# A change to a kernel

A Trainium2 kernel in Tile for eight cores. Each change is traced through the code before it is run; then its result is given, and at the end why.

## The inputs

From the reference program:

~~~python
kernel_name = 'mk_macaron_d2_jaxref_r8_7416b0'
~~~

The reference program's inputs, by name, type and shape, before any split over the cores:

~~~text
L0_attn_x: bfloat16 [4, 1024, 128]
L0_attn_Wq: bfloat16 [128, 128]
L0_attn_bq: bfloat16 [128]
L0_attn_Wk: bfloat16 [128, 128]
L0_attn_bk: bfloat16 [128]
L0_attn_Wv: bfloat16 [128, 128]
L0_attn_bv: bfloat16 [128]
L0_attn_Wo: bfloat16 [128, 128]
L0_attn_bo: bfloat16 [128]
L0_attn_projection: bfloat16 [16, 32, 8]
L0_ffn_expert_sel: bfloat16 [32, 128]
L0_ffn_keys: bfloat16 [32, 128, 64]
L0_ffn_values: bfloat16 [32, 64, 128]
L1_attn_P_q: bfloat16 [16, 128, 64]
L1_attn_P_k: bfloat16 [16, 128, 64]
L1_attn_P_v: bfloat16 [16, 128, 64]
L1_attn_P_o: bfloat16 [16, 128, 64]
L1_ffn_Wg: bfloat16 [128, 8]
L1_ffn_W1: bfloat16 [8, 128, 512]
L1_ffn_b1: bfloat16 [8, 512]
L1_ffn_W2: bfloat16 [8, 512, 128]
L1_ffn_b2: bfloat16 [8, 128]
~~~

## The kernel

This version passes the check below. Parts that the changes do not touch are left out, as marked.

~~~python
import numpy as np
import concourse.bass as bass
import concourse.tile as tile
from concourse import mybir
from concourse.libnrt import PhysicalAddress, get_dma_mask_from_physical, logical_to_physical_core_id
F32 = mybir.dt.float32
F16 = mybir.dt.float16
BF = mybir.dt.bfloat16
ALU = mybir.AluOpType
AF = mybir.ActivationFunctionType
AX = mybir.AxisListType
GROUPS = [list(range(8))]
PAIRS = [[0, 1], [2, 3], [4, 5], [6, 7]]
STOP = 99
def input_shard_spec():
    return {"L0_attn_x": (("core_a", "core_b"), None, None)}
def _tables():
    p = np.arange(128)
    f16 = np.zeros((128, 580), np.float16)
    f16[:, 0:128] = np.eye(128)
    f16[:, 128:256] = p[:, None] < p[None, :]
    f16[:, 256:384] = p[:, None] <= p[None, :]
# ... lines 23 to 47 left out
def kernel(tc, ins, outs):
    nc = tc.nc
    V, S, P, T = nc.vector, nc.scalar, nc.gpsimd, nc.tensor
# ... lines 51 to 61 left out
    with st:
        cp = st.enter_context(tc.sbuf_pool(name="const", bufs=1))
        wk = st.enter_context(tc.sbuf_pool(name="work", bufs=2))
        hp = st.enter_context(tc.sbuf_pool(name="hid", bufs=6))
        def ct(shape, dt, name):
            return cp.tile(shape, dt, name=name)
# ... lines 68 to 77 left out
        ident = c16[:, 0:128]
        LT = c16[:, 128:256]
        bm = c16[:, 384:388]
        hsel = c16[:, 388:452]
        AT = c16[:, 452:580]
# ... lines 83 to 109 left out
        b2 = ct([8, 128], BF, "b2")
# ... lines 111 to 125 left out
        w1r = wk.tile([128, 8, 512], BF, name="d16", bufs=2)
# ... lines 127 to 146 left out
        P.affine_select(out=cmask[:, 0:128], in_=cmask[:, 0:128], pattern=[[-1, 128]], compare_op=ALU.is_ge, fill=-1.0e30, base=0, channel_multiplier=1)
# ... lines 148 to 151 left out
        def prep_w1(e0, e1):
            for e in range(e0, e1):
                for h in range(2):
                    P.tensor_tensor(w1p[:, e, h * 256 : h * 256 + 256], w1[:, e, h * 256 : h * 256 + 256], w1r[:, e, h * 256 : h * 256 + 256], ALU.subtract)
            if e0 == 0:
                P.tensor_copy(b1f[:], b1[:])
            n = 16 * (e1 - e0)
            nc.sync.dma_start(out=w1p[0:1, e0:e1, :].rearrange("o e f -> o (e f)"), in_=b1f[16 * e0 : 16 * e1, :])
        x = ct([128, 4, 128], F32, "xres")
        xin2 = xin[:].rearrange("p (j a) d -> p j a d", a=2)
        mm = T.matmul
        E = mybir.EngineType
        def warm(bank, n):
            for _ in range(n):
                mm(bank, lhsT=tenth[:], rhs=tenth[:].unsqueeze(1).to_broadcast([128, 4, 128]), start=True, stop=True, skip_group_check=True)
        class LN:
            def __init__(self, update=None):
                self.st = wk.tile([128, 4, 6], F32, name="bnst")
                self.mv = wk.tile([128, 4, 2], F32, name="bnmv")
                self.ve = wk.tile([128, 4], F32, name="ve")
                self.rs = wk.tile([128, 4], F32, name="rs")
                if update is None:
                    return
                for h in (0, 2):
                    update(h)
# ... lines 177 to 185 left out
                self.rstd(2)
            def half(self, h, update):
                for j in (h, h + 1):
                    update(j)
                    self.stats(j)
                for j in (h, h + 1):
                    self.aggr(j)
                self.rstd(h)
            def stats(self, j):
                V.bn_stats(self.st[:, j, :], x[:, j, :])
            def aggr(self, j):
                V.bn_aggr(self.mv[:, j, :], self.st[:, j, :])
            def rstd(self, q):
                V.tensor_scalar(self.ve[:, q : q + 2], self.mv[:, q : q + 2, 1], 1e-5, None, ALU.add)
                P.tensor_tensor(self.rs[:, q : q + 2], self.ve[:, q : q + 2], mhalf[:, 0:2], ALU.pow)
        junk = ct([128, 1], F32, "junk")
        def table(func, ln=None):
            S.activation(junk[:], mhalf[:, 0:1] if ln is None else ln.mv[:, 3, 1:2], func, scale=0.0)
        class Transposed:
            def __init__(self, ps, fill, one=False, tag="sm"):
                self.ps, self.fill, self.tag = ps, fill, tag
                self.xn = wk.tile([128, 4, 128], F16, name="xn")
                if one:
                    P.memset(self.xn[:, :, 0:1], 1.0)
                self.xnT = wk.tile([128, 512], F16, name="xnT")
            def half(self, hh):
                pt = self.ps.tile([128, 2, 128], F16, name=self.tag, bufs=2 if self.tag == "sm" else 1)
                for j in (2 * hh, 2 * hh + 1):
                    self.fill(self.xn[:, j, :], j)
                    T.transpose(pt[:, j - 2 * hh, :], self.xn[:, j, :], ident)
                (V.tensor_copy if hh else S.copy)(self.xnT[:, hh * 256 : hh * 256 + 256], pt[:].rearrange("p a b -> p (a b)"))
        def transposed(ps, fill, one=False, tag="sm"):
            t = Transposed(ps, fill, one, tag)
            t.half(0)
            t.half(1)
            return t.xnT
        def normalized(ln, one):
            f = 1 if one else 0
            return lambda o, j: V.tensor_scalar(o[:, f:], x[:, j, f:], ln.mv[:, j, 0:1], ln.rs[:, j : j + 1], ALU.subtract, ALU.mult)
        def layernorm_T(ps, ln, one=False, tag="sm"):
            return transposed(ps, normalized(ln, one), one, tag)
        outv = out[:, :, :].rearrange("b (j a p) d -> b a p j d", a=2, p=128)
        ob = ct([128, 4, 128], BF, "ob")
        fin = {}
        def finish(h):
            if not fin:
                every = wk.tile([128, 8, 512], BF, name="d16", bufs=2)
# ... lines 233 to 247 left out
            with tc.If(pid == 0):
                for r in range(8):
                    src = every[:, r] if r else ob[:, h : h + 2]
                    eng = (nc.sync, nc.scalar)[r % 2] if h else nc.sync
                    eng.dma_start(out=outv[r // 2, r % 2][:, h : h + 2], in_=src)
        eselT = ct([128, 32], F16, "eselT")
        kcol = keys[:].rearrange("d e f -> d (e f)").rearrange("d (p t) -> d t p", t=16)
        def prep_ffn(ps):
            pe = ps.tile([128, 32], BF, name="sm", bufs=2)
            T.transpose(pe[:], esel[:], identb[0:32, 0:32])
            V.tensor_copy(eselT[:], pe[:])
        def ffn0(ps, ln, mid, late):
            xcT = transposed(ps, lambda o, j: V.tensor_scalar(o, x[:, j, :], ln.mv[:, j, 0:1], None, ALU.subtract))
            rs = ln.rs
            rsb = rs[:].unsqueeze(2).to_broadcast([128, 4, 32])
            lg = ps.tile([128, 4, 32], F32, name="sm", bufs=2)
            for j in range(4):
                mm(lg[:, j, :], lhsT=xcT[:, j * 128 : (j + 1) * 128], rhs=eselT[:], start=True, stop=True, skip_group_check=True)
            hs = {}
            def up(t):
                ph = ps.tile([128, 512], F32, name="ph", bufs=4)
                mm(ph[:], lhsT=kcol[:, t, :], rhs=xcT[:], start=True, stop=True)
                r = hp.tile([128, 512], F16, name="r", bufs=16)
                S.activation(r[:], ph[:], AF.Relu)
                hs[t] = r
            up(0)
            up(1)
            lgs = wk.tile([128, 4, 32], F32, name="lgs")
            V.tensor_tensor(lgs[:], lg[:], rsb, ALU.mult)
            th = wk.tile([128, 4, 32], F32, name="th")
            S.activation(th[:], lgs[:], AF.Tanh, scale=0.5)
            mx = wk.tile([128, 4, 8], F32, name="mx")
            msk = wk.tile([128, 4, 32], F32, name="msk")
            gt = wk.tile([128, 4, 128], F16, name="gt")
            gp = ps.tile([128, 4, 128], F16, name="sm", bufs=2)
# ... lines 283 to 301 left out
            g16 = wk.tile([128, 512], F16, name="g16")
            V.tensor_copy(g16[:], gp[:].rearrange("p a b -> p (a b)"))
            y = ps.tile([128, 4, 128], F32, name="y", bufs=1)
            pool_t = (3, 8)
            hh_ = {}
            def gate(t):
                hh_[t] = hp.tile([128, 512], F16, name="h", bufs=8)
                (P if t in pool_t else V).tensor_tensor(hh_[t][:], hs[t][:], g16[:], ALU.mult)
            order = [0, 1, 2, 4, 5, 6, 3, 7, 9, 10, 8, 11, 12, 13, 14, 15]
            def down(k):
                t = order[k]
                for j in range(4):
                    mm(y[:, j, :], lhsT=hh_[t][:, j * 128 : (j + 1) * 128], rhs=vals[:, t, :], start=(k == 0 and j == 0), stop=(k == 15), skip_group_check=True)
# ... lines 315 to 329 left out
            warm(ps.tile([128, 512], F32, name="ph", bufs=4)[:], 8)
# ... lines 331 to 337 left out
        def prep_attn0_pool():
            P.memset(pexp[:], 0.0)
            for g in range(4):
                P.tensor_tensor(
                    pexp[:, g, g * 32 : (g + 1) * 32].rearrange("p (h d) -> p h d", h=4),
                    proj[:, g, :].unsqueeze(1).to_broadcast([128, 4, 8]),
                    bm.unsqueeze(2).to_broadcast([128, 4, 8]),
                    ALU.mult,
                )
        def prep_attn0(ps):
            pp = ps.tile([128, 4, 128], F16, name="ph", bufs=4)
            for g in range(4):
                T.transpose(pp[:, g, :], pexp[:, g, :], ident)
            pw = ps.tile([128, 2, 128], F32, name="pr", bufs=1)
            for i in range(2):
                mm(pw[:, i, :], lhsT=wqkv[:, i * 128 : (i + 1) * 128], rhs=AT, start=True, stop=True, skip_group_check=True)
            S.copy(wT[:, :, 1:128], pw[:, :, 1:128])
            S.copy(Pblk[:], pp[:].rearrange("p a b -> p (a b)"))
        def prep_attn0_late(ps):
            pz = ps.tile([128, 384], F32, name="pr", bufs=1)
            mm(pz[:], lhsT=AT, rhs=wqkv[:], start=True, stop=False)
            mm(pz[:], lhsT=ident[0:1, :], rhs=brow[0:1, 0:3, :], start=False, stop=True)
            for i, W in enumerate((WkP, WqP)):
                pm = ps.tile([128, 512], F32, name="ph", bufs=4)
                mm(pm[:], lhsT=wT[:, 1 - i, :], rhs=Pblk[:], start=True, stop=True)
                S.copy(W[:], pm[:])
            S.copy(wqkvp[:], pz[:])
        def attn0(ps, ln):
            xnT = layernorm_T(ps, ln, True)
            qk32 = wk.tile([128, 4, 256], F32, name="qsq", bufs=1)
            v1 = wk.tile([128, 4, 16, 9], BF, name="v1")
            P.memset(v1[:, :, :, 8:9], 1.0)
            ss = wk.tile([128, 4, 32], F32, name="ss")
            nrm = wk.tile([128, 4, 32], F32, name="nrm")
            rk = wk.tile([128, 4, 16], F32, name="rk")
            vk = wk.tile([128, 4, 16, 9], BF, name="vk")
            nq = wk.tile([128, 4, 16], F16, name="nq")
            kvp = ps.tile([128, 4, 36], F32, name="y", bufs=1)
            kf = []
            def sums(q):
                V.tensor_reduce(ss[:, q, 16:32], qk32[:, q, 128:256].rearrange("p j (h d) -> p j h d", d=8), AX.X, ALU.add)
                S.activation(nrm[:, q, 16:32], ss[:, q, 16:32], AF.Sqrt)
            def recip(q):
                V.tensor_scalar(nrm[:, q, 16:32], nrm[:, q, 16:32], 1e-8, None, ALU.add)
                V.reciprocal(rk[:, q], nrm[:, q, 16:32])
            def scale_v(i):
                V.tensor_tensor(vk[:, i], v1[:, i], rk[:, i, :].unsqueeze(2).to_broadcast([128, 16, 9]), ALU.mult)
            def kv(i):
                for g in range(4):
                    mm(kvp[:, g, :], lhsT=kf[i][:, g * 128 : (g + 1) * 128], rhs=vk[:, i, 4 * g : 4 * g + 4, :], start=(i == 0 and g == 0), stop=False, skip_group_check=True)
                mm(kvp[:].rearrange("p g c -> p (g c)"), lhsT=tenth[:], rhs=v1[:, i], start=False, stop=(i == 3), skip_group_check=True)
            def proj_qkv(j):
                xj = xnT[:, j * 128 : (j + 1) * 128]
                tag = "pr" if j == 2 else "sm"
                pq_ = ps.tile([128, 384], F32, name=tag, bufs=1 if j == 2 else 2)
                mm(pq_[:], lhsT=xj, rhs=wqkvp[:], start=True, stop=True)
                S.activation(qk32[:, j, :], pq_[:, 0:256], AF.Square)
                V.tensor_copy(v1[:, j, :, 0:8], pq_[:, 256:384].rearrange("p (h d) -> p h d", h=16))
            def proj_k(j):
                pk_ = ps.tile([128, 512], F32, name="ph", bufs=4)
                mm(pk_[:], lhsT=xnT[:, j * 128 : (j + 1) * 128], rhs=WkP[:], start=True, stop=True)
                kt = wk.tile([128, 512], F16, name="kf", bufs=4)
                kf.append((kt, pk_))
            def relu_k(j):
                kt, pk_ = kf[j]
                S.activation(kt[:], pk_[:], AF.Relu)
                kf[j] = kt
# ... lines 405 to 424 left out
            kvx = wk.tile([128, 4, 9], F32, name="kvx")
            for h in range(4):
                V.tensor_copy(kvx[32 * h : 32 * h + 32], kvp[32 * h : 32 * h + 32, :, 9 * h : 9 * h + 9])
            kva = wk.tile([128, 8, 36], F32, name="kva")
# ... lines 429 to 435 left out
            for g in range(4):
                pf = ps.tile([128, 512], F32, name="ph", bufs=4)
                mm(pf[:], lhsT=WqP[:, g * 128 : (g + 1) * 128], rhs=xnT[:], start=True, stop=True)
                q_ = wk.tile([128, 512], F16, name="kf", bufs=4)
# ... lines 440 to 443 left out
            pnT = ps.tile([16, 4, 128], F16, name="sm", bufs=2)
            for j in range(4):
                T.transpose(pnT[:, j, :], nq[:, j, :], ident)
            nqT = wk.tile([16, 512], F16, name="nqT")
            V.tensor_copy(nqT[:], pnT[:].rearrange("p a b -> p (a b)"))
            xb = wk.tile([128, 4, 128], F32, name="xb", bufs=1)
            P.tensor_tensor(xb[:], x[:], brow[:, 3, :].unsqueeze(1).to_broadcast([128, 4, 128]), ALU.add)
            prep_w1(4, 8)
            pg = ps.tile([128, 8], F32, name="pr", bufs=1)
# ... lines 453 to 461 left out
            kvs = wk.tile([128, 4, 9], F32, name="kvs")
            base = (pid // 2) * 2
            V.tensor_tensor(
                kvs[:].rearrange("p g c -> p (g c)"),
                kva[:, bass.ds(base, 1), :].rearrange("p a c -> p (a c)"),
                kva[:, bass.ds(base + 1, 1), :].rearrange("p a c -> p (a c)"),
                ALU.add,
            )
            kvb = wk.tile([128, 4, 4, 9], BF, name="kvb")
# ... lines 471 to 473 left out
            kss = ps.tile([16, 144], F32, name="sm", bufs=2)
            for g in range(4):
                mm(kss[:, 36 * g : 36 * g + 36], lhsT=hsel[:, g * 16 : g * 16 + 16], rhs=kvb[:, g].rearrange("p h c -> p (h c)"), start=True, stop=True, skip_group_check=True)
            ks = wk.tile([16, 144], F16, name="ks")
            V.tensor_copy(ks[:], kss[:])
            o4s = []
            for hh in range(2):
                op = ps.tile([128, 2, 144], F32, name="ph", bufs=4)
                for i in range(2):
                    js = slice((2 * hh + i) * 128, (2 * hh + i + 1) * 128)
                    for g in range(4):
                        mm(op[:, i, 36 * g : 36 * g + 36], lhsT=qp[g][:, js], rhs=kvb[:, g].rearrange("p h c -> p (h c)"), start=(g == 0 and i == 0), stop=False, skip_group_check=True)
                o4s.append(op)
            for hh in range(2):
                for i in range(2):
                    js = slice((2 * hh + i) * 128, (2 * hh + i + 1) * 128)
                    mm(o4s[hh][:, i, :], lhsT=nqT[:, js], rhs=ks[:], start=False, stop=True, skip_group_check=True)
            o4s = [o_[:].rearrange("p j (h c) -> p j h c", c=9) for o_ in o4s]
            den = wk.tile([128, 4, 16], F32, name="den")
            o16 = wk.tile([128, 4, 128], F16, name="o16")
            y = ps.tile([128, 4, 128], F32, name="y", bufs=1)
            pts = []
            for hh in range(2):
                q = slice(2 * hh, 2 * hh + 2)
                V.scalar_tensor_tensor(den[:, q], nrm[:, q, 0:16], 1e-6, o4s[hh][:, :, :, 8], ALU.mult, ALU.max)
            for hh in range(2):
                q = slice(2 * hh, 2 * hh + 2)
                V.reciprocal(den[:, q], den[:, q])
            for hh in range(2):
                pt = ps.tile([128, 2, 128], F16, name="sm", bufs=2)
                for j in (2 * hh, 2 * hh + 1):
                    V.tensor_tensor(o16[:, j].rearrange("p (h d) -> p h d", d=8), o4s[hh][:, j - 2 * hh, :, 0:8], den[:, j, :].unsqueeze(2).to_broadcast([128, 16, 8]), ALU.mult)
                    T.transpose(pt[:, j - 2 * hh, :], o16[:, j, :], ident)
                oT = wk.tile([128, 2, 128], F16, name="oT")
                S.copy(oT[:], pt[:])
                pts.append(oT)
            table(AF.Exp)
            for hh in range(2):
                for j in (2 * hh, 2 * hh + 1):
                    mm(y[:, j, :], lhsT=pts[hh][:, j - 2 * hh, :], rhs=wo[:], start=True, stop=True, skip_group_check=True)
            for s_ in range(2):
                for half in range(2):
                    prep_P(ps, "q", "k", M16, 8.0, s_, half, S, "ph", 4)
            warm(ps.tile([128, 512], F32, name="ph", bufs=4)[:], 6)
            return LN(lambda j: V.tensor_tensor(x[:, j, :], y[:, j, :], xb[:, j, :], ALU.add))
        def moe_up(hs, g, ps, xnT, tag, h=None, bufs=2):
            q, e = divmod(g, 8)
            ph = ps.tile([128, 1024], F32, name=tag, bufs=bufs)[:].rearrange("p (c t) -> p c t", c=4)
            for c in range(4):
                mm(ph[:, c, :], lhsT=w1p[:, e, c * 128 : (c + 1) * 128], rhs=xnT[:, q * 256 : q * 256 + 256], start=True, stop=True, skip_group_check=True)
            if h is None:
                h = hp.tile([128, 4, 256], F16, name="gh", bufs=8)[:]
            S.activation(h, ph, AF.Gelu)
            hs[g] = h
        def moe(ps, xnT, hs, end=None):
            last = end is None
            lgp = ps.tile([128, 4, 8], F32, name="sm", bufs=2)
            for j in range(4):
                mm(lgp[:, j, :], lhsT=xnT[:, j * 128 : (j + 1) * 128], rhs=wgp[:], start=True, stop=True, skip_group_check=True)
            lg = wk.tile([128, 4, 8], F32, name="mlg")
            V.tensor_copy(lg[:], lgp[:])
            m1v = wk.tile([128, 4, 1], F32, name="m1v")
            V.tensor_reduce(m1v[:, :, 0], lg[:], AX.X, ALU.max)
            m12 = wk.tile([128, 4, 16], F16, name="m12")
            b8 = [128, 4, 8]
            V.tensor_tensor(m12[:, :, 0:8], lg[:], m1v[:].to_broadcast(b8), ALU.is_equal)
            l2 = wk.tile([128, 4, 8], F32, name="l2")
            V.scalar_tensor_tensor(l2[:], m12[:, :, 0:8], -1.0e30, lg[:], ALU.mult, ALU.add)
            m2v = wk.tile([128, 4, 1], F32, name="m2v")
            V.tensor_reduce(m2v[:, :, 0], l2[:], AX.X, ALU.max)
            V.tensor_tensor(m12[:, :, 8:16], l2[:], m2v[:].to_broadcast(b8), ALU.is_equal)
            cps = ps.tile([16, 4], F32, name="sm", bufs=2)
            for j in range(4):
                mm(cps[:, j : j + 1], lhsT=m12[:, j, :], rhs=ones_c[:], start=True, stop=True, skip_group_check=True)
            cnt = wk.tile([16, 4], F32, name="cnt")
            V.tensor_copy(cnt[:], cps[:])
            call = wk.tile([16, 8, 4], F32, name="call")
            with tc.collective(replica_groups=GROUPS, shared_outs=[call[:]], sems=1) as cc:
                (recv,) = cc.sems
                cc.remote_dma_broadcast_einops(call[:], cnt[:], remote_sem=recv, repeat="R p f -> S p R f")
                cc.wait_inc(recv, 16, acquire=[call[:]])
            ex = wk.tile([128, 4, 9], F32, name="ex")
            V.tensor_tensor(ex[:, :, 0:8], lg[:], m1v[:].to_broadcast(b8), ALU.subtract)
            V.tensor_tensor(ex[:, :, 8:9], m2v[:], m1v[:], ALU.subtract)
            ee = wk.tile([128, 4, 9], F32, name="ee")
            tt = wk.tile([128, 4, 9], F32, name="tt")
            S.activation(tt[:], ex[:], AF.Tanh, scale=0.5)
            rt = wk.tile([128, 4, 9], F32, name="rt")
            V.tensor_scalar(rt[:], tt[:], -1.0, 1.0, ALU.mult, ALU.add)
            V.reciprocal(rt[:], rt[:])
            V.scalar_tensor_tensor(ee[:], tt[:], 1.0, rt[:], ALU.add, ALU.mult)
            se = wk.tile([128, 4, 1], F32, name="se")
            V.tensor_reduce(se[:, :, 0], ee[:, :, 0:8], AX.X, ALU.add)
            de = wk.tile([128, 4, 1], F32, name="de")
            V.scalar_tensor_tensor(de[:], se[:], 1e-9, ee[:, :, 8:9], ALU.mult, ALU.add)
            V.tensor_scalar(de[:], de[:], 1.0, 2.0, ALU.add, ALU.mult)
            g12 = wk.tile([128, 4, 2], F32, name="g12")
            V.reciprocal(g12[:, :, 0:1], de[:])
            V.tensor_tensor(g12[:, :, 1:2], g12[:, :, 0:1], ee[:, :, 8:9], ALU.mult)
            wm = wk.tile([128, 4, 2, 8], F32, name="wm")
            V.tensor_tensor(wm[:], m12[:].rearrange("p j (a e) -> p j a e", a=2), g12[:].unsqueeze(3).to_broadcast([128, 4, 2, 8]), ALU.mult)
            def weights():
                tmp = wk.tile([16, 4, 32], F32, name="ctmp")
                cf = call[:].rearrange("p r j -> p (r j)")
                V.tensor_tensor(tmp[:], per[:, 0:128].rearrange("p (j c) -> p j c", j=4), cf.unsqueeze(1).to_broadcast([16, 4, 32]), ALU.mult)
                off = wk.tile([16, 4], F32, name="coff")
                V.tensor_reduce(off[:], tmp[:], AX.X, ALU.add)
                tot = wk.tile([16, 1], F32, name="ctot")
                V.tensor_reduce(tot[:], cf, AX.X, ALU.add)
                r16 = wk.tile([16, 4, 16], F32, name="r16")
                t16 = wk.tile([16, 16], F32, name="t16")
                V.tensor_scalar(t16[:], per[:, 144:160], tot[:, 0:1], None, ALU.mult)
                for j in range(4):
                    V.scalar_tensor_tensor(r16[:, j, :], per[:, 128:144], off[:, j : j + 1], t16[:], ALU.mult, ALU.add)
                pos = ps.tile([128, 4, 16], F32, name="sm", bufs=2)
                mm(pos[:].rearrange("p a b -> p (a b)"), lhsT=LT, rhs=m12[:].rearrange("p a b -> p (a b)"), start=True, stop=False, skip_group_check=True)
                mm(pos[:].rearrange("p a b -> p (a b)"), lhsT=ones16[:], rhs=r16[:].rearrange("p a b -> p (a b)"), start=False, stop=True, skip_group_check=True)
                kw = wk.tile([128, 4, 16], F32, name="kw")
                V.scalar_tensor_tensor(kw[:], pos[:], 2048.0, wm[:].rearrange("p j a e -> p j (a e)"), ALU.is_lt, ALU.mult)
                wt = wk.tile([128, 4, 8], F32, name="wt")
                V.tensor_tensor(wt[:], kw[:, :, 0:8], kw[:, :, 8:16], ALU.add)
                return wt
            ln = LN()
            nxt = None if last else Transposed(ps, normalized(ln, False))
            def down(g, wt):
                q, e = divmod(g, 8)
                ye = ps.tile([128, 2, 128], F32, name="ye", bufs=2)
                for c in range(4):
                    for i in range(2):
                        mm(ye[:, i, :], lhsT=hs[g][:, c, i * 128 : (i + 1) * 128], rhs=w2[:, e, c, :], start=(c == 0 and i == 0), stop=(c == 3), skip_group_check=True)
                def upd(j, o=None):
                    V.scalar_tensor_tensor(x[:, j, :] if o is None else o, ye[:, j - 2 * q, :], wt[:, j, e : e + 1], x[:, j, :], ALU.mult, ALU.add)
                if e < 7:
                    upd(2 * q)
                    upd(2 * q + 1)
                elif last:
                    for j in (2 * q, 2 * q + 1):
                        upd(j, ob[:, j, :])
                else:
                    ln.half(2 * q, upd)
            more = {}
            def up(g):
                if last and g % 4 == 0:
                    more[0] = wk.tile([128, 4, 1024], F16, name="et", bufs=2)[:].rearrange("p k (c t) -> p k c t", c=4)
                moe_up(hs, g, ps, xnT, "ph", more[0][:, g % 4] if last else None)
            if last:
                for g in range(8, 12):
                    up(g)
            else:
                for g in range(3):
                    up(g)
            wt = weights()
            w16 = wk.tile([128, 4, 8], F16, name="w16")
            V.tensor_copy(w16[:], wt[:])
            pwT = ps.tile([8, 4, 128], F16, name="sm", bufs=2)
            for j in range(4):
                T.transpose(pwT[:, j, :], w16[:, j, :], ident)
            wT8 = wk.tile([8, 4, 128], F16, name="wT8")
            V.tensor_copy(wT8[:], pwT[:])
            pb2 = ps.tile([128, 4, 128], F32, name="sm", bufs=2)
            for j in range(4):
                mm(pb2[:, j, :], lhsT=wT8[:, j, :], rhs=b2[:], start=True, stop=True, skip_group_check=True)
            V.tensor_tensor(x[:], pb2[:], x[:], ALU.add)
            if last:
                for g in range(16):
                    if g < 4:
                        up(12 + g)
                    down(g, wt)
                return
            for g in range(3, 16):
                up(g)
                down(g - 3, wt)
                if g == 12:
                    nxt.half(0)
            return end(lambda g: down(g, wt), nxt, ln)
        M16 = ct([128, 16, 128], F16, "M16")
        W16 = ct([128, 16, 128], F16, "W16")
        dsc = nc.dram_tensor("dsc", [16, 512], F16)
        tr = {}
        def prep_T(ps, nm_, src, half, eng, tag, bufs):
            if half == 0:
                tr[nm_] = ct([128, 8, 128], BF, nm_ + "T")
            tp = ps.tile([128, 4, 128], BF, name=tag, bufs=bufs)
            for i in range(4):
                p_ = half * 4 + i
                T.transpose(tp[:, i, :], src[:, 2 * p_ : 2 * p_ + 2, :].rearrange("p a b -> p (a b)"), identb[:])
            eng(tr[nm_][:, half * 4 : half * 4 + 4, :], tp[:])
        def prep_P(ps, l_, r_, res, c_, s_, half, eng, tag, bufs):
            Mv = res[:].rearrange("d (p s) c -> d p s c", s=2)
            pm = ps.tile([128, 4, 128], F32, name=tag, bufs=bufs)
            for i in range(4):
                p_ = half * 4 + i
                mm(pm[:, i, :], lhsT=tr[l_][64 * s_ : 64 * s_ + 64, p_, :], rhs=tr[r_][64 * s_ : 64 * s_ + 64, p_, :], start=True, stop=True, skip_group_check=True)
            o = Mv[:, half * 4 : half * 4 + 4, s_, :]
            if eng is S:
                S.mul(o, pm[:], c_)
            else:
                V.tensor_scalar(o, pm[:], c_, None, ALU.mult)
        at = {}
        def exchange(q):
            c = slice(256 * q, 256 * q + 256)
            xnT, xo = at["xnT"], at["xo"]
            with tc.collective(replica_groups=GROUPS, shared_outs=[xo[:, c]], sems=1, stream="pair%d" % q) as cc:
                (recv,) = cc.sems
                for arm in tc.SwitchCoreId([mybir.EngineType.Pool], n=128):
                    me = arm.pa
                    peer = PhysicalAddress.from_phys(logical_to_physical_core_id(arm.logical ^ 1, arm.logical // 128))
                    cc.remote_dma(xo[:, c], xnT[:, c], remote_sem=recv, pid=peer.pnc, routing_id=peer.rid, dma_engine_mask=get_dma_mask_from_physical(me.phys, peer.phys))
                cc.wait_inc(recv, 16, acquire=[xo[:, c]])
        zs = {}
        adds = []
        ets = {}
        def zhead(ps, q, h, tag, bufs):
            xnT = at["xnT"]
            pz = ps.tile([128, 512], F32, name=tag, bufs=bufs)[:, 0:256]
            mm(pz, lhsT=M16[:, h, :], rhs=xnT[:, 256 * q : 256 * q + 256], start=True, stop=True)
            zt = wk.tile([128, 256], F16, name="zt", bufs=5)
            on_v = h % 2 == 0 or h == 15 if q else h % 3 < 2
            (V.tensor_copy if on_v else S.copy)(zt[:], pz)
            zs[q, h] = zt
        def rowtile(lg, o, h, j, et):
            w = 128 * (j + 1)
            big = j >= 2
            xnT, xo = at["xnT"], at["xo"]
            zj = zs[j // 2, h][:, (j % 2) * 128 : (j % 2) * 128 + 128]
            mm(lg[:, o - w : o], lhsT=zj, rhs=xnT[:, 0:w], start=True, stop=False, skip_group_check=True)
            mm(lg[:, o : o + w], lhsT=zj, rhs=xo[:, 0:w], start=big, stop=False, skip_group_check=True)
            if j == 0:
                mm(lg[:, o - 128 : o + 128], lhsT=identb[:], rhs=cmask[:], start=False, stop=True, skip_group_check=True)
            else:
                mm(lg[:, o - 128 : o], lhsT=identb[:], rhs=cmask[:, 0:128], start=False, stop=True, skip_group_check=True)
                mm(lg[:, o + w - 128 : o + w], lhsT=identb[:], rhs=cmask[:, 128:256], start=False, stop=True, skip_group_check=True)
            nm = wk.tile([128, 1], F32, name="nm", bufs=8)
            V.tensor_reduce(nm[:], lg[:, o - w : o + w], AX.X, ALU.max, negate=True)
            c = 512 if big else 256
            S.activation(et[:, c - w : c + w], lg[:, o - w : o + w], AF.Exp, bias=nm[:, 0:1], accum_out=at["SS"][:, h, j : j + 1])
        def diag(q, h, e2, split=False):
            dg = wk.tile([128, 2, 128], BF, name="dg", bufs=6)
            if split:
                for i in (1, 0):
                    P.tensor_tensor(dg[:, i], e2[:, i], identb[:], ALU.mult)
            else:
                P.tensor_tensor(dg[:], e2, identb[:].unsqueeze(1).to_broadcast([128, 2, 128]), ALU.mult)
            def add():
                dps = at["dps"]
                for i in (1, 0):
                    j = 2 * q + i
                    mm(dps[:, h, j : j + 1], lhsT=dg[:, i, :], rhs=ones_c[:], start=(q == 0 and h == 0 and i == 1), stop=True, skip_group_check=True)
            adds.append(add)
        def headA(ps, h, tag, ztag, zbufs):
            if h % 4 == 0:
                ets[0] = wk.tile([128, 4, 1024], BF, name="et", bufs=2)[:].rearrange("p k (s c) -> p (k s) c", s=2)
# ... lines 726 to 729 left out
            rowtile(ps.tile([128, 512], F32, name="t1", bufs=3) if tag == "t1" else ps.tile([128, 1024], F32, name=tag, bufs=2), 256, h, 1, et[:, s0 + 1])
            if "dps" in at and h >= 4:
                adds.pop(0)()
            rowtile(ps.tile([128, 512], F32, name="sm", bufs=2), 256, h, 0, et[:, s0])
# ... lines 734 to 736 left out
        def attn1_start(ps, down, nxt, ln):
            at["xnT"] = nxt.xnT
            at["xo"] = wk.tile([128, 512], F16, name="xo")
            at["SS"] = wk.tile([128, 16, 4], F32, name="SS")
            exchange(0)
            with tc.manual_schedule(engines={E.PE, E.Activation, E.DVE, E.Pool}):
# ... lines 743 to 745 left out
                down(14)
                zhead(ps, 0, 1, "sm", 2)
                down(15)
                headA(ps, 0, "ph", "sm", 2)
                nxt.half(1)
                for h in range(1, 4):
                    headA(ps, h, "ph", "sm", 2)
        def attn1(psX):
            exchange(1)
            xnT = at["xnT"]
            SS = at["SS"]
            dbank = psX.tile([128, 512], F32, name="dps", bufs=1)
            at["dps"] = dps = dbank[:, 0:64].rearrange("p (h j) -> p h j", j=4)
            y = [dbank[:, 64:320].rearrange("p (j d) -> p j d", j=2)]
            dd = wk.tile([128, 16, 4], F16, name="dd")
            sx = [hp.tile([128, 512], F16, name="r", bufs=16) for h in range(16)]
            d16 = [wk.tile([128, 16, 256], F16, name="d16", bufs=2) for q in range(2)]
            def ratio(q, h0, h1):
                rS = wk.tile([128, 16, 2], F32, name="rS")
                js = slice(2 * q, 2 * q + 2)
                V.reciprocal(rS[:, h0:h1], SS[:, h0:h1, js])
                V.tensor_tensor(dd[:, h0:h1, js], dps[:, h0:h1, js], rS[:, h0:h1], ALU.mult)
            def turn(q, h0, h1):
                pdT = ps.tile([16, 2, 128], F16, name="lgB", bufs=1)
                for i in range(2):
                    T.transpose(pdT[0 : h1 - h0, i, :], dd[:, h0:h1, 2 * q + i], ident)
                return pdT
            def turned(h0, h1, pdT):
                ddT = wk.tile([16, 256], F16, name="ddT")
                V.tensor_copy(ddT[0 : h1 - h0, :], pdT[0 : h1 - h0].rearrange("p a b -> p (a b)"))
                return ddT
            def spread(q, h0, h1, ddT):
                o = dsc[h0:h1, 256 * q : 256 * q + 256]
                nc.sync.dma_start(out=o, in_=ddT[0 : h1 - h0, :])
                for a_ in range(h0, h1, 8):
                    b_ = min(a_ + 8, h1)
                    nc.sync.dma_start(out=d16[q][:, a_:b_, :], in_=dsc[a_:b_, 256 * q : 256 * q + 256][None].partition_broadcast(128)[:, 0])
            def scale(q, h, eng):
                c = slice(256 * q, 256 * q + 256)
                eng.tensor_tensor(sx[h][:, c], d16[q][:, h, :], xnT[:, c], ALU.mult)
            ydone = [0, 0]
            def out_proj(q, upto):
                if len(y) <= q:
                    y.append(ps.tile([128, 2, 128], F32, name="lgB", bufs=1))
                for h in range(ydone[q], upto):
                    for i in range(2):
                        j = 2 * q + i
                        mm(y[q][:, i, :], lhsT=sx[h][:, j * 128 : (j + 1) * 128], rhs=W16[:, h, :], start=(q == 1 and h == 0 and i == 0), stop=(h == 15), skip_group_check=True)
                ydone[q] = upto
            ln = LN()
            upd = lambda j: V.tensor_tensor(x[:, j, :], y[j // 2][:, j % 2, :], x[:, j, :], ALU.add)
            cut = {8: (0, 7), 12: (7, 11)}
            def headB(h):
                if h % 2 == 0:
                    ets[1] = wk.tile([128, 4, 1024], BF, name="et", bufs=2)
                et = ets[1]
                s0 = 2 * (h % 2)
                lg = ps.tile([128, 1024], F32, name="lgA", bufs=3)
                rowtile(lg, 512, h, 3, et[:, s0 + 1])
                for _ in range(max(len(adds) - 1, 0) if h else 2):
                    adds.pop(0)()
                if h == 2:
                    ratio(0, 0, 16)
                if h in cut:
                    ratio(1, *cut[h])
                if h < 14:
                    zhead(ps, 1, h + 2, "lgB", 1)
                if h == 13:
                    upd(0)
                    upd(1)
                if h == 14:
                    ln.aggr(0)
                    ln.aggr(1)
                    ln.rstd(0)
                lg = ps.tile([128, 1024], F32, name="lgA", bufs=3)
                rowtile(lg, 512, h, 2, et[:, s0])
                if h == 2:
                    spread(0, 0, 16, turned(0, 16, turn(0, 0, 16)))
                if h in cut:
                    spread(1, *cut[h], turned(*cut[h], turn(1, *cut[h])))
                if h == 13:
                    ln.stats(0)
                    ln.stats(1)
                if 5 <= h < 13:
                    scale(0, 2 * (h - 5), P)
                    scale(0, 2 * (h - 5) + 1, P)
                if 13 <= h < 15:
                    for k_ in range(3):
                        scale(1, 3 * (h - 13) + k_, P)
                diag(1, h, et[:, s0 : s0 + 2, 384:512], h == 15)
                if 8 <= h < 13:
                    out_proj(0, (2, 6, 9, 12, 16)[h - 8])
                if h >= 13:
                    warm(ps.tile([128, 512], F32, name="lgB", bufs=1)[:], 2)
            hs = {}
            up = lambda g: moe_up(hs, g, ps, nxt.xnT, "lgA", None, 3)
            everything = {E.PE, E.Activation, E.DVE, E.Pool}
            with tc.psum_pool(name="psE", bufs=1, reuse_waits="tile") as ps:
                with tc.manual_schedule(engines=everything):
                    for h in range(4, 16):
                        headA(ps, h, "t1", "z", 2)
            with tc.psum_pool(name="psF", bufs=1, reuse_waits="tile") as ps, tc.manual_schedule(engines=everything):
                nxt = Transposed(ps, normalized(ln, True), True, "lgB")
                for h in range(16):
                    headB(h)
                table(AF.Gelu)
                while len(adds) > 1:
                    adds.pop(0)()
                ratio(1, 11, 15)
                pT = turn(1, 11, 15)
                nxt.half(0)
                up(0)
                ddT = turned(11, 15, pT)
                pd = ps.tile([128, 1024], F32, name="lgA", bufs=3)
                pds = [pd[:, 256 * i : 256 * i + 256] for i in range(4)]
                def spread_mm(i, ddT, k_, n, start):
                    mm(pds[i], lhsT=rep[0:n, k_ * 128 : (k_ + 1) * 128], rhs=ddT[0:n, :], start=start, stop=True, skip_group_check=True)
                def scale_p(i):
                    V.tensor_tensor(sx[11 + i][:, 256:512], pds[i], xnT[:, 256:512], ALU.mult)
                for i in range(4):
                    spread_mm(i, ddT, i, 4, i % 2 == 0)
                adds.pop(0)()
                scale(1, 6, V)
                scale(1, 7, V)
                scale_p(0)
                ratio(1, 15, 16)
                pT = turn(1, 15, 16)
                out_proj(1, 8)
                up(1)
                scale_p(1)
                ddT = turned(15, 16, pT)
                pds.append(ps.tile([128, 1024], F32, name="lgA", bufs=3)[:, 0:256])
                spread_mm(4, ddT, 0, 1, True)
                scale_p(2)
                scale_p(3)
                for h in range(8, 11):
                    scale(1, h, V)
                scale_p(4)
                out_proj(1, 16)
                up(2)
                ln.half(2, upd)
                for g in range(3, 5):
                    up(g)
                nxt.half(1)
                for g in range(5, 8):
                    up(g)
            return nxt.xnT, hs
        def run():
            with tc.psum_pool(name="psA", bufs=1, reuse_waits="tile") as ps:
                with tc.manual_schedule(engines={E.PE, E.Activation, E.DVE, E.Pool}):
                    warm(ps.tile([128, 512], F32, name="ph", bufs=4)[:], 10)
                    ln = LN(lambda j: V.tensor_copy(x[:, j, :], xin2[:, j, bass.ds(par, 1), :].rearrange("p a d -> p (a d)")))
                    prep_ffn(ps)
                    prep_attn0_pool()
                    P.tensor_copy(wT[:, :, 0], bcol[:])
                    def late():
                        prep_attn0_late(ps)
                        table(AF.Sqrt)
                    ln = ffn0(ps, ln, lambda: prep_attn0(ps), late)
                if STOP <= 1:
                    return
                with tc.manual_schedule(engines={E.PE, E.Activation, E.DVE}):
                    ln = attn0(ps, ln)
                    if STOP <= 2:
                        return
                def late():
                    table(AF.Gelu)
                    for s_ in range(2):
                        for half in range(2):
                            prep_P(ps, "v", "o", W16, 1.0, s_, half, S, "ph", 4)
                with tc.manual_schedule(engines={E.PE, E.Activation, E.DVE, E.Pool}):
                    ln = ffn0(ps, ln, lambda: None, late)
                    xnT = layernorm_T(ps, ln, True)
                if STOP <= 3:
                    return
            with tc.psum_pool(name="psD", bufs=1, reuse_waits="tile") as ps:
                moe(ps, xnT, {}, lambda down, nxt, ln: attn1_start(ps, down, nxt, ln))
                if STOP <= 4:
                    return
            with tc.psum_pool(name="psX", bufs=1, reuse_waits="tile") as ps:
                xnT, hs = attn1(ps)
                if STOP <= 5:
                    return
            with tc.psum_pool(name="psG", bufs=1, reuse_waits="tile") as ps:
                moe(ps, xnT, hs)
        run()
        if STOP < 99:
            V.tensor_copy(ob[:], x[:])
        finish(0)
        finish(2)
~~~

## The check

Each version is built for the chip and then run in the instruction-level simulator with its race detector on. The run must end, and the outputs must be finite and agree with the reference within bounds. A version can fail by a data race, a semaphore race, a deadlock, NaN or inf, wrong values, a read of memory that it has not written, or a refusal by the build. The simulator fills memory that was never written with NaN and refuses most reads of bytes that still belong to an earlier tile. Tile gives a tile its slot at its first write; tiles of one tag take their slots in the order in which the code first writes them, while other ready work may be reordered; a deadlock over slots is found when the kernel is built.

## Change 1, to the kernel above

~~~diff
--- before.py
+++ after.py
@@ -208,12 +208,12 @@
                 if one:
                     P.memset(self.xn[:, :, 0:1], 1.0)
                 self.xnT = wk.tile([128, 512], F16, name="xnT")
-            def half(self, hh):
+            def half(self, hh, eng=None):
                 pt = self.ps.tile([128, 2, 128], F16, name=self.tag, bufs=2 if self.tag == "sm" else 1)
                 for j in (2 * hh, 2 * hh + 1):
                     self.fill(self.xn[:, j, :], j)
                     T.transpose(pt[:, j - 2 * hh, :], self.xn[:, j, :], ident)
-                (V.tensor_copy if hh else S.copy)(self.xnT[:, hh * 256 : hh * 256 + 256], pt[:].rearrange("p a b -> p (a b)"))
+                (eng or (V.tensor_copy if hh else S.copy))(self.xnT[:, hh * 256 : hh * 256 + 256], pt[:].rearrange("p a b -> p (a b)"))
         def transposed(ps, fill, one=False, tag="sm"):
             t = Transposed(ps, fill, one, tag)
             t.half(0)
@@ -525,9 +525,8 @@
                 h = hp.tile([128, 4, 256], F16, name="gh", bufs=8)[:]
             S.activation(h, ph, AF.Gelu)
             hs[g] = h
-        def moe(ps, xnT, hs, end=None):
-            last = end is None
-            lgp = ps.tile([128, 4, 8], F32, name="sm", bufs=2)
+        def route(ps, xnT, tag="sm", bufs=2, between=lambda: None):
+            lgp = ps.tile([128, 4, 8], F32, name=tag, bufs=bufs)
             for j in range(4):
                 mm(lgp[:, j, :], lhsT=xnT[:, j * 128 : (j + 1) * 128], rhs=wgp[:], start=True, stop=True, skip_group_check=True)
             lg = wk.tile([128, 4, 8], F32, name="mlg")
@@ -542,11 +541,17 @@
             m2v = wk.tile([128, 4, 1], F32, name="m2v")
             V.tensor_reduce(m2v[:, :, 0], l2[:], AX.X, ALU.max)
             V.tensor_tensor(m12[:, :, 8:16], l2[:], m2v[:].to_broadcast(b8), ALU.is_equal)
-            cps = ps.tile([16, 4], F32, name="sm", bufs=2)
+            between()
+            cps = ps.tile([16, 4], F32, name=tag, bufs=bufs)
             for j in range(4):
                 mm(cps[:, j : j + 1], lhsT=m12[:, j, :], rhs=ones_c[:], start=True, stop=True, skip_group_check=True)
             cnt = wk.tile([16, 4], F32, name="cnt")
             V.tensor_copy(cnt[:], cps[:])
+            return lg, m1v, m2v, m12, cnt
+        def moe(ps, xnT, hs, end=None, rt_=None):
+            last = end is None
+            lg, m1v, m2v, m12, cnt = rt_ or route(ps, xnT)
+            b8 = [128, 4, 8]
             call = wk.tile([16, 8, 4], F32, name="call")
             with tc.collective(replica_groups=GROUPS, shared_outs=[call[:]], sems=1) as cc:
                 (recv,) = cc.sems
@@ -623,26 +628,31 @@
                 for g in range(3):
                     up(g)
             wt = weights()
-            w16 = wk.tile([128, 4, 8], F16, name="w16")
-            V.tensor_copy(w16[:], wt[:])
-            pwT = ps.tile([8, 4, 128], F16, name="sm", bufs=2)
-            for j in range(4):
-                T.transpose(pwT[:, j, :], w16[:, j, :], ident)
-            wT8 = wk.tile([8, 4, 128], F16, name="wT8")
-            V.tensor_copy(wT8[:], pwT[:])
-            pb2 = ps.tile([128, 4, 128], F32, name="sm", bufs=2)
-            for j in range(4):
-                mm(pb2[:, j, :], lhsT=wT8[:, j, :], rhs=b2[:], start=True, stop=True, skip_group_check=True)
-            V.tensor_tensor(x[:], pb2[:], x[:], ALU.add)
+            def bias():
+                w16 = wk.tile([128, 4, 8], F16, name="w16")
+                V.tensor_copy(w16[:], wt[:])
+                pwT = ps.tile([8, 4, 128], F16, name="sm", bufs=2)
+                for j in range(4):
+                    T.transpose(pwT[:, j, :], w16[:, j, :], ident)
+                wT8 = wk.tile([8, 4, 128], F16, name="wT8")
+                V.tensor_copy(wT8[:], pwT[:])
+                pb2 = ps.tile([128, 4, 128], F32, name="sm", bufs=2)
+                for j in range(4):
+                    mm(pb2[:, j, :], lhsT=wT8[:, j, :], rhs=b2[:], start=True, stop=True, skip_group_check=True)
+                V.tensor_tensor(x[:], pb2[:], x[:], ALU.add)
             if last:
                 for g in range(16):
                     if g < 4:
                         up(12 + g)
                     down(g, wt)
+                    if g == 3:
+                        bias()
                 return
             for g in range(3, 16):
                 up(g)
                 down(g - 3, wt)
+                if g == 4:
+                    bias()
                 if g == 12:
                     nxt.half(0)
             return end(lambda g: down(g, wt), nxt, ln)
@@ -804,39 +814,40 @@
                 rowtile(lg, 512, h, 3, et[:, s0 + 1])
                 for _ in range(max(len(adds) - 1, 0) if h else 2):
                     adds.pop(0)()
-                if h == 2:
-                    ratio(0, 0, 16)
-                if h in cut:
-                    ratio(1, *cut[h])
+                if h == 3:
+                    spread(0, 0, 16, turned(0, 16, turn(0, 0, 16)))
+                if h - 1 in cut:
+                    c_ = cut[h - 1]
+                    spread(1, *c_, turned(*c_, turn(1, *c_)))
                 if h < 14:
                     zhead(ps, 1, h + 2, "lgB", 1)
-                if h == 13:
+                if h == 14:
                     upd(0)
                     upd(1)
-                if h == 14:
+                if h == 15:
                     ln.aggr(0)
                     ln.aggr(1)
                     ln.rstd(0)
                 lg = ps.tile([128, 1024], F32, name="lgA", bufs=3)
                 rowtile(lg, 512, h, 2, et[:, s0])
                 if h == 2:
-                    spread(0, 0, 16, turned(0, 16, turn(0, 0, 16)))
+                    ratio(0, 0, 16)
                 if h in cut:
-                    spread(1, *cut[h], turned(*cut[h], turn(1, *cut[h])))
-                if h == 13:
+                    ratio(1, *cut[h])
+                if h == 14:
                     ln.stats(0)
                     ln.stats(1)
-                if 5 <= h < 13:
-                    scale(0, 2 * (h - 5), P)
-                    scale(0, 2 * (h - 5) + 1, P)
-                if 13 <= h < 15:
-                    for k_ in range(3):
-                        scale(1, 3 * (h - 13) + k_, P)
+                if 6 <= h < 14:
+                    scale(0, 2 * (h - 6), P)
+                    scale(0, 2 * (h - 6) + 1, P)
+                if h == 14:
+                    for k_ in range(4):
+                        scale(1, k_, P)
                 diag(1, h, et[:, s0 : s0 + 2, 384:512], h == 15)
-                if 8 <= h < 13:
-                    out_proj(0, (2, 6, 9, 12, 16)[h - 8])
+                if 8 <= h < 14:
+                    out_proj(0, (2, 4, 7, 10, 13, 16)[h - 8])
                 if h >= 13:
-                    warm(ps.tile([128, 512], F32, name="lgB", bufs=1)[:], 2)
+                    warm(ps.tile([128, 512], F32, name="lgB", bufs=1)[:], 2 if h < 15 else 4)
             hs = {}
             up = lambda g: moe_up(hs, g, ps, nxt.xnT, "lgA", None, 3)
             everything = {E.PE, E.Activation, E.DVE, E.Pool}
@@ -853,7 +864,8 @@
                     adds.pop(0)()
                 ratio(1, 11, 15)
                 pT = turn(1, 11, 15)
-                nxt.half(0)
+                nxt.half(0, V.tensor_copy)
+                warm(ps.tile([128, 512], F32, name="lgB", bufs=1)[:], 2)
                 up(0)
                 ddT = turned(11, 15, pT)
                 pd = ps.tile([128, 1024], F32, name="lgA", bufs=3)
@@ -865,8 +877,8 @@
                 for i in range(4):
                     spread_mm(i, ddT, i, 4, i % 2 == 0)
                 adds.pop(0)()
-                scale(1, 6, V)
-                scale(1, 7, V)
+                for h in range(4, 8):
+                    scale(1, h, V)
                 scale_p(0)
                 ratio(1, 15, 16)
                 pT = turn(1, 15, 16)
@@ -887,9 +899,10 @@
                 for g in range(3, 5):
                     up(g)
                 nxt.half(1)
-                for g in range(5, 8):
-                    up(g)
-            return nxt.xnT, hs
+                rt_ = route(ps, nxt.xnT, "lgB", 1, lambda: up(5))
+                up(6)
+                up(7)
+            return nxt.xnT, hs, rt_
         def run():
             with tc.psum_pool(name="psA", bufs=1, reuse_waits="tile") as ps:
                 with tc.manual_schedule(engines={E.PE, E.Activation, E.DVE, E.Pool}):
@@ -923,11 +936,11 @@
                 if STOP <= 4:
                     return
             with tc.psum_pool(name="psX", bufs=1, reuse_waits="tile") as ps:
-                xnT, hs = attn1(ps)
+                xnT, hs, rt_ = attn1(ps)
                 if STOP <= 5:
                     return
             with tc.psum_pool(name="psG", bufs=1, reuse_waits="tile") as ps:
-                moe(ps, xnT, hs)
+                moe(ps, xnT, hs, None, rt_)
         run()
         if STOP < 99:
             V.tensor_copy(ob[:], x[:])
~~~

### Trace

1. Hunks in order.
   - `Transposed.half` gains `eng`, choosing the engine that copies `pt` (PSUM) to `xnT`.
   - `moe` is split: `route` (logits, top-2, counts) takes `tag`, `bufs`, `between`, and returns `lg, m1v, m2v, m12, cnt`.
   - The b2 product moves into `bias()`, called after `down(3)` in the last layer and after `down(1)` (g == 4) in the first; PSUM tag "sm", `x`.
   - `headB`: `turn`/`turned`/`spread` move to one head after `ratio`. `upd`, `stats` and `aggr` move one head later, `scale` and `out_proj` counts shift, and `warm` grows at h = 15.
   - Tail of `attn1`: `nxt.half(0, V.tensor_copy)`, then a `warm` on "lgB".
   - Heads 4..7 of `scale(1, ...)` go on Vector.
   - `route` is called on "lgB" with one slot, with `up(5)` in between. `rt_` is passed on to `moe`.

2. `route` names. Is `b8` defined in both halves? The old line `b8 = [128, 4, 8]` stays in `route`, after `m12`, and a new one is added in `moe`. `lg, m1v, m2v, m12, cnt` are all returned, and `weights` reads `m12` by closure. The call `moe(ps, xnT, hs, None, rt_)` gives `end=None`, so `last` is true. Names close.

3. `bias()` timing. In the first layer, g = 3 does `down(0)`, g = 4 does `down(1)` and then bias. `down(7)`, which calls `ln.half(0, upd)`, comes at g = 10. The statistics therefore see the bias. In the last layer bias follows `down(3)`, and `down(7)`, the first to write `ob` from `x`, comes later. Addition order changes only rounding. For psD, "sm" takes 2 banks, "ph" 2 x 2 banks and "ye" 2, which makes 8 as before. Nothing here fails.

4. `headB`, q = 0. At h = 2 `ratio(0, 0, 16)` runs after the pops that precede it in the old order too, so `dps` is no less complete. At h = 3 `turn` writes "lgB", `turned` copies it on Vector, and then `zhead` writes the next "lgB" tile. Reader before next writer: no cycle. `scale(0, ...)` covers heads 0,1 at h = 6, and 14,15 at h = 13. `out_proj(0, ...)` reaches 2 at h = 8 (scaled: 0..5), 7 at h = 10 (scaled: 0..9) and 16 at h = 13, after the last two scales of that head. `upd(0)`, `upd(1)` at h = 14 follow it, stats come later in h = 14, aggr at h = 15.

5. `headB`, q = 1. `cut` gives ratio at h = 8 and h = 12, spread at h = 9 (heads 0..6) and h = 13 (heads 7..10). `scale` covers 0..3 on GpSimd at h = 14, 4..7 on Vector in the tail, 8..10 on Vector, and 11..15 through `scale_p`. Is any head missed? 4 + 4 + 3 + 5 = 16, none missed. `out_proj(1, 8)` comes after the scales of 0..7.

6. The tail. PSUM in this section: "dps" 1 bank, "lgA" 3 x 2 banks, "lgB" 1 bank, total 8. So "lgB" has one slot. The lines are, in order:
   `pT = turn(1, 11, 15)`: the Tensor engine transposes into `pdT`, a "lgB" tile.
   `nxt.half(0, V.tensor_copy)`: with `Transposed(ps, ..., True, "lgB")`, `pt = self.ps.tile(..., name=self.tag, bufs=2 if self.tag == "sm" else 1)`, so `pt` is also "lgB" with one slot.
   `warm(ps.tile(... name="lgB", bufs=1) ...)`: a third "lgB" tile.
   `up(0)` on "lgA".
   `ddT = turned(11, 15, pT)`: `V.tensor_copy(ddT..., pdT...)`, the only reader of `pdT`.
   Can `pt` have its slot while `pdT` is unread? Its first write, `T.transpose(pt[...], ...)`, must wait until `turned` has copied `pdT`, because the slot belongs to `pdT` until its last access.

7. Vector order there: the two fills of `xn` (`normalized`), then the `pt` to `xnT` copy, then the `turned` copy of `pdT`. The region is under `tc.manual_schedule(engines=everything)`, and `everything` contains `E.DVE` and `E.PE`, so Vector keeps the written order. The `pt` copy needs the two `pt` transposes. Those need the slot of `pdT`. That slot is freed by the `turned` copy, which sits behind the `pt` copy on the same in-order engine. This is a cycle: pt copy -> transposes -> release of `pdT` -> `turned` -> pt copy.

8. Was the cycle there before the change? Before, hh = 0 used `S.copy`. Vector then did fills and the `turned` copy without waiting on `pt`; the Tensor engine's transposes waited for that copy; ScalarE's copy waited for the transposes. ScalarE's later `up(0)` Gelu also waited, and nothing led back. The engine change closes the loop. The Trainium skill's PSUM page says the VectorE and ScalarE queues are strict FIFO, so once in the queue the `turned` copy cannot overtake either.

9. Is any escape possible? A second "lgB" slot would need a ninth bank, and `bufs=1` is written in each call. Different engines for the two copies would avoid it, but both lines say `V.tensor_copy`. `pT` has no earlier read: `turn` only returns it. If `manual_schedule` let Vector reorder, `turned` could go first. Yet the argument naming the engines and the hand interleaving in this section point to fixed order on those engines.

10. Is the similar place later in the tail sound? `turn(1, 15, 16)` takes "lgB"; `out_proj(1, 8)` then first writes `y[1]` in "lgB" and waits for `turned(15, 16, pT)`. Between them Vector has `scale_p(1)`, reading an "lgA" tile already written by earlier Tensor instructions. No loop.

11. `route` on "lgB": `y[1]` is read by `ln.half(2, upd)`, then `nxt.half(1)` writes and copies `pt`, then `lgp` is written and copied to `lg`, `up(5)` uses "lgA", then `cps` is written and copied to `cnt`. Each reader comes before the next tile of the tag. This part is ordered.

12. Weighing: the routing split, bias move and head shifts hold up. The `pt` copy moved to Vector ahead of `turned` forms a slot cycle on every schedule that keeps Vector's written order. It should be met when the kernel is built, before any value is computed. The forecast is a deadlock over the "lgB" slot.

Verdict before the run: it deadlocks (chance of passing: 6 in 100).

### Result

The version deadlocked.

~~~text
concourse.bass_interp.DeadlockException: Deadlock detected!
Tile lgB_2677 (needed by I-2679, InstMatmult from kernel.py::215) is waiting for a slot of tag 'lgB' (without tag= or offset=, a tile's tag is its name) of pool 'psF' (bufs=1); all of that tag's slots are held by lgB_2674.
If the tiles on a line above must be live at the same time, raise bufs= for their tag or give some of them another tag.
Core 0, ins I-2681, InstMatmult from kernel.py::215 deadlocked waiting for instruction I-2679, InstMatmult from kernel.py::215 to start in instruction I-2681
Core 0, ins I-2682, InstTensorCopy from kernel.py::216 deadlocked waiting for instruction I-2679, InstMatmult from kernel.py::215 to complete in instruction I-2682
Core 0, ins I-2682, InstTensorCopy from kernel.py::216 deadlocked waiting for instruction I-2681, InstMatmult from kernel.py::215 to complete in instruction I-2682
Core 0, ins I-2684, InstMatmult from kernel.py::166 deadlocked waiting for instruction I-2679, InstMatmult from kernel.py::215 to start in instruction I-2684
Core 0, ins I-2684, InstMatmult from kernel.py::166 deadlocked waiting for instruction I-2681, InstMatmult from kernel.py::215 to start in instruction I-2684
Core 0, ins I-2685, InstMatmult from kernel.py::166 deadlocked waiting for instruction I-2684, InstMatmult from kernel.py::166 to start in instruction I-2685
Core 0, ins I-2687, InstMatmult from kernel.py::523 deadlocked waiting for instruction I-2682, InstTensorCopy from kernel.py::216 to complete in instruction I-2687
Core 0, ins I-2687, InstMatmult from kernel.py::523 deadlocked waiting for instruction I-2685, InstMatmult from kernel.py::166 to start in instruction I-2687
Core 0, ins I-2688, InstMatmult from kernel.py::523 deadlocked waiting for instruction I-2682, InstTensorCopy 
~~~

## Trying a fix

Steps 6 and 7 found this. `lgB_2674` is `pdT`; I-2679 and I-2681 are the `pt` transposes, I-2682 the Vector copy. I-2684 and I-2685 are `warm`, I-2687 is `up(0)`. The message is cut afterwards. Repair: `turned(11, 15, pT)` before `nxt.half`.

~~~diff
--- before.py
+++ after.py
@@ -865,8 +865,8 @@
                 ratio(1, 11, 15)
                 pT = turn(1, 11, 15)
+                ddT = turned(11, 15, pT)
                 nxt.half(0, V.tensor_copy)
                 warm(ps.tile([128, 512], F32, name="lgB", bufs=1)[:], 2)
                 up(0)
-                ddT = turned(11, 15, pT)
                 pd = ps.tile([128, 1024], F32, name="lgA", bufs=3)
                 pds = [pd[:, 256 * i : 256 * i + 256] for i in range(4)]
~~~

Vector now copies `pdT` before the fills and the `pt` copy, so the slot is free without waiting on `pt`. The transposes behind `pdT` need only earlier work. `ddT` keeps its tag and slot count, and PSUM stays at 8 banks. The later "lgB" tiles and the four "lgA" tiles around `pds` each have their readers in order. A hidden fault in left-out lines or in the moved scales and `bias` remains possible, but a pass is likely. Chance of passing: 88 in 100.

The patched version passed the check.

The pass confirms that copying `pdT` first removes the slot cycle and that nothing else in change 1 fails the check; no hunk was tested alone, and the patched version was not run on a chip. The patch cures the fault and keeps the Vector copy. It gives up the overlap of the fills with the transposes into `pdT`. The default `S.copy` in `half(0)` would also break the cycle, but drops that line of the change.

## Why change 1 failed

In a section that keeps an engine's written order, the last reader of a single-slot tile must not stand behind an instruction of that same engine that needs the tag's next tile. The rule comes from `bufs=1`, from `E.DVE` in `manual_schedule` and from the message. Before the change `S.copy` protected these lines: the wait for the next tile fell on ScalarE, so Vector could still reach the copy in `turned`.

On a chip. The build stops while the instructions are being ordered, so no program exists and nothing reaches a chip.

The trace in hindsight. The forecast was right. Steps 6 and 7 decided it, and both hold. Recounted: step 6's 1 + 3 x 2 + 1 = 8 banks holds, and so does step 5's 4 + 4 + 3 + 5 = 16 heads. Step 9 leaned on a guess, that `manual_schedule` keeps Vector's written order; the message, with the Vector copy blocked on the transposes and the slot never freed, bears it out. Step 8 drew on the strict FIFO queue, which was not needed, since the cycle is found in the build. Steps 10 and 11 fit the patched version, which passes with those lines unchanged.

To carry over. When a copy out of a single-slot PSUM tag is moved to another engine inside a hand-ordered section, check that the reader of the slot's earlier tile does not stand later on that same engine.
